# A change to a kernel

A Trainium2 kernel in raw Bass. Each change is traced through the code before it is run; then its result is given, and at the end why.

## The inputs

From the reference program:

~~~python
kernel_name = 'mk_vit_tower_cls_d1_tok_img512_r4_f48026'
~~~

The reference program's inputs, by name, type and shape:

~~~text
x: float32 [8, 512, 64, 2]
cls_tok: float32 [1, 1, 128]
L0_tok_w1: float32 [64, 8]
L0_tok_w2: float32 [64, 8]
L0_tok_w3: float32 [64, 64]
L0_tok_w4: float32 [64, 8]
L0_tok_w5: float32 [64, 8]
L0_tok_w6: float32 [64, 64]
L0_tok_w7: float32 [64, 8]
L0_tok_w8: float32 [64, 8]
L0_tok_w9: float32 [64, 64]
L0_tok_w10: float32 [64, 8]
L0_tok_w11: float32 [64, 8]
L0_tok_w12: float32 [64, 64]
L0_tok_alpha: float32 [1]
L0_tok_gamma: float32 [1]
L0_attn_Wq: float32 [128, 512]
L0_attn_Wk: float32 [128, 512]
L0_attn_rel_content_bias: float32 [1, 8, 1, 64]
L0_ffn_Wr: float32 [128, 8]
L0_ffn_br: float32 [8]
L0_ffn_W1: float32 [8, 128, 512]
L0_ffn_b1: float32 [8, 512]
L0_ffn_W2: float32 [8, 512, 128]
L0_ffn_b2: float32 [8, 128]
~~~

## The kernel

This version passes the check below. Parts that the changes do not touch are left out, as marked.

~~~python
from contextlib import ExitStack
import numpy as np
import concourse.bass as bass
from concourse import mybir
B, L, C = 8, 512, 64
D = 2 * C
DQ = C // 8
ATT = 4
H, DK = 8, 64
DV = D // H
EX, F = 8, 512
P = 128
LT = L // P
FB = F // P
LN_EPS = 1e-5
F32 = mybir.dt.float32
F32R = mybir.dt.float32r
U32 = mybir.dt.uint32
ACT = mybir.ActivationFunctionType
ALU = mybir.AluOpType
AX_X = mybir.AxisListType.X
ROWS = 32
SHIFT = 3 * DQ
VW = C + 2
TOK = B * L + B
TILE = 256
HALF = TILE // P
CAP = -(-TOK // TILE) * TILE
XROWS = EX * CAP + TILE
RW = P + 2
NT = (2 * TOK + EX * (TILE - 1)) // TILE
THR = CAP // TILE
DUMP = TOK
ZROWS = TOK + TILE
FW_B1, FW_W2, FW_B2 = F, F + FB, F + FB + F
FW = FW_B2 + D
FBUF = 3
C_ID, C_SEL, C_HALF, C_IOTA = 0, P, 3 * P, 4 * P
C_MQ, C_MK, C_ONE, C_NHALF = C_IOTA + EX, C_IOTA + EX + 1, C_IOTA + EX + 2, C_IOTA + EX + 3
C_OWN = C_NHALF + 1
C_ONES = C_OWN + ATT
C_W = C_ONES + P
R_LT, R_DOWN, R_ECAP = C_W, C_W + P, C_W + P + EX
R_THR = R_ECAP + EX
R_TRI = R_THR + THR
R_TILE = R_TRI + EX * EX
R_ID = R_TILE + NT
R_DUMP = R_ID + B * LT + 1
R_W = R_DUMP + HALF
def constants():
    c = np.zeros((P, R_W), np.float32)
    c[:, C_ID:C_ID + P] = np.eye(P)
    for h in range(H):
        for part in range(2):
            for d in range(DV):
                c[(h % 4) * 2 * DV + part * DV + d, C_SEL + (h // 4) * P + h * DV + d] = 0.5
    c[:, C_HALF:C_HALF + P] = 0.5 * np.eye(P)
    c[:, C_IOTA:C_IOTA + EX] = np.arange(EX)
    for a in range(ATT):
        r = a * ROWS
        c[r:r + ROWS, C_OWN + a] = 1.0
        c[r + DQ:r + 2 * DQ, C_MQ] = -1.0
        c[r + SHIFT + 1, C_MQ] = -1.0
        c[r + 2 * DQ:r + 3 * DQ, C_MK] = -1.0
        c[r + SHIFT:r + SHIFT + 2, C_MK] = 1.0
        c[r + SHIFT:r + SHIFT + 2, C_ONE] = 1.0
    c[:, C_NHALF] = -0.5
    c[:, C_ONES:C_ONES + P] = 1.0
    p = np.arange(P)
    c[:, R_LT:R_LT + P] = p[:, None] < p[None, :]
    c[:, R_DOWN:R_DOWN + EX] = EX - np.arange(EX)
    c[:, R_ECAP:R_ECAP + EX] = CAP * np.arange(EX)
    c[:, R_THR:R_THR + THR] = TILE * np.arange(THR) + 1
    e = np.arange(EX)
    c[:, R_TRI:R_TRI + EX * EX] = (e[None, :] <= e[:, None]).reshape(1, -1)
    c[:, R_TILE:R_TILE + NT] = np.arange(NT)
    c[:, R_ID:R_ID + B * LT] = P * np.arange(B * LT)[None, :] + p[:, None]
    c[:, R_ID + B * LT] = B * L + p
    c[:, R_DUMP:R_DUMP + HALF] = DUMP + P * np.arange(HALF)[None, :] + p[:, None]
    return c
ELEMENT_KINDS = {"exp": LT, "tanh": 4 * LT}
RING = 4
LAG = 4
W_SLOTS = {"k": 1, "q": 1, "v": 1, "max": 1, "shift": 1, "norm": 1, "exp": 1, "tanh": 1, "ft": 1, "fu": 2, "fy": 1}
M_KINDS = ("xT", "tk", "tq", "g", "mix", "yT", "logits", "rank")
def parse(text):
    steps = []
    for w in text.split():
        k = w.rstrip("0123456789") if w not in ("ln1", "ln2", "top2") else w
        steps.append((k, int(w[len(k):] or 0)))
    return steps
FIRST_HALF = parse("""
    k q v0 setup0 v1 max0 max1 max2 max3 max4 max5 max6 max7 setup1 max8 max9 max10 max11 max12 max13 max14
    max15 setup2 neg shift qshift exp0 exp1 exp2 exp3 setup3 exp4 exp5 exp6 exp7 setup4 exp8 exp9 exp10 exp11
    setup5 exp12 exp13 exp14 exp15
""")
ORDER = parse("""
    norm0 norm1 norm2 norm3 ln1 xT xp k q tk tq v0 g0 v1 g1 tanh0 max0 tanh1 tanh2 max1 tanh3 max2 g2
    tanh4 max3 tanh5 tanh6 g3 tanh7 max4 tanh8 tanh9 tanh10 tanh11 max5 tanh12 tanh13 g4 max6 max7
    tanh14 tanh15 g5 max8 tanh16 tanh17 tanh18 max9 tanh19 g6 max10 tanh20 tanh21
    tanh22 max11 tanh23 g7 tanh24 max12 max13 tanh25 tanh26 tanh27 max14 tanh28 max15
    tanh29 neg tanh30 tanh31 shift qshift mix mid exp0 exp1 exp2 ln2 exp3 exp4 exp5 exp6 yT exp7
    exp8 logits top2 exp9 exp10 exp11 exp12 rank exp13 exp14 exp15
""")
FIRST_KINDS = ("k", "q", "v", "max", "neg", "shift", "qshift", "exp")
CLASS_AT = {"tanh4": "cls0", "tanh7": "clp0 cls1", "tanh12": "cls2", "tanh14": "clp2 cls3", "tanh16": "clp3 cls4",
            "tanh19": "cls5", "tanh22": "clp5 cls6"}
def experts():
    steps = [("ft", 0), ("fu", 0), ("ft", 1)]
    for i in range(NT):
        steps += [("fu", i + 1)] * (i + 1 < NT) + [("ft", i + 2)] * (i + 2 < NT) + [("fy", i)]
    return steps
def plan():
    steps = [(k, i, 0) for k, i in FIRST_HALF]
    for b in range(B):
        for k, i in ORDER:
            if k not in FIRST_KINDS:
                steps.append((k, i, b))
            elif b + 1 < B:
                steps.append((k, i, b + 1))
            if b == B - 1:
                steps += [(ck, ci, B) for ck, ci in parse(CLASS_AT.get(f"{k}{i}", ""))]
    steps.append(("sched", 0, B))
    return steps + [(k, i, B) for k, i in experts()]
def with_uses(steps):
    out, waiting, full = [], [], []
    def use():
        nonlocal full
        u = waiting.pop(0)
        out.extend(full + [("use", u[1], u[2], u[0])])
        full = [("read", u[1], u[2], u[0])] * ((u[1] + 1) % ELEMENT_KINDS[u[0]] == 0)
        if u[0] == "exp":
            out.extend(full)
            full = []
    for s in steps:
        if s[0] in ELEMENT_KINDS:
            out.append(s)
            waiting.append(s)
            if len(waiting) > LAG:
                use()
            continue
        needs = {"norm": "exp", "mix": "tanh"}.get(s[0])
        if needs:
            while any(w[0] == needs and w[2] == s[2] for w in waiting):
                use()
            out.extend(full)
            full = []
        out.append(s)
    while waiting:
        use()
    return out + full
PLAN = with_uses(plan())
def places():
    w, e, m, nw, ne, nm = {}, {}, {}, 0, 0, 0
    for s in PLAN:
        w[s], e[s], m[s] = nw, ne, nm
        nw += W_SLOTS.get(s[0], 0)
        ne += s[0] in ELEMENT_KINDS
        nm += s[0] in M_KINDS
    return w, e, m
W_AT, E_AT, M_AT = places()
def slot(s, j=0):
    return (W_AT[s] + j) % RING
def eslot(s):
    return E_AT[s] % RING
def tile(t):
    return slice(t * P, (t + 1) * P)
def build(nc, A):
    with ExitStack() as ctx:
        def sb(name, shape, dt=F32):
            return ctx.enter_context(nc.sbuf_tensor(name, shape, dt))
        def sem(name):
            return ctx.enter_context(nc.semaphore(name))
        con = sb("con", [P, R_W])
        wqk = sb("wqk", [P, 2 * P])
        wv = sb("wv", [P, ATT * C])
        wr = sb("wr", [P, EX])
        brb = sb("brb", [P, EX])
        ag = sb("ag", [P, 2])
        biasT = sb("biasT", [DK, H])
        clsr = sb("clsr", [B, D])
        clsx = sb("clsx", [B, D])
        hc = sb("hc", [B, D])
        mh, ml = sb("mh", [P, H, P], F32R), sb("ml", [P, H, P], F32R)
        u = sb("u", [P, H])
        rreph, rrepl = sb("rreph", [P, P], F32R), sb("rrepl", [P, P], F32R)
        greph, grepl = sb("greph", [P, P], F32R), sb("grepl", [P, P], F32R)
        kc = sb("kc", [DK, H])
        cc = sb("cc", [P, 24])
        xin = sb("xin", [P, L])
        trnd = sb("trnd", [P, L], F32R)
        kz = sb("kz", [P, ATT, L], F32R)
        kk = sb("kk", [P, L], F32R)
        qs = sb("qs", [P, L], F32R)
        v1h, v1l = sb("v1h", [P, LT * ATT, VW], F32R), sb("v1l", [P, LT * ATT, VW], F32R)
        nm = sb("nm", [P, LT, P])
        e = sb("e", [P, RING, L])
        eh, el = sb("eh", [P, RING, L], F32R), sb("el", [P, RING, L], F32R)
        ot = sb("ot", [P, ATT, L])
        AT = sb("AT", [P, 2, L])
        h1 = sb("h1", [P, 2, LT, D])
        x = sb("x", [P, LT, D])
        xT, yT = sb("xT", [P, 2, L]), sb("yT", [P, L])
        xh, xl = sb("xh", [P, 2, L], F32R), sb("xl", [P, 2, L], F32R)
        vz = sb("vz", [P, 2, LT, H, P], F32R)
        gf = sb("gf", [P, L])
        gh, gl = sb("gh", [P, 2, L], F32R), sb("gl", [P, 2, L], F32R)
        tk, tq = sb("tk", [P, L]), sb("tq", [P, L])
        colc = sb("colc", [P, B])
        sm = sb("sm", [P, 160])
        rows = sb("rows", [P, 2, LT, RW])
        crows = sb("crows", [P, 2, RW])
        pr = sb("pr", [P, 2, LT, EX])
        one = sb("one", [P, 2, LT, EX])
        am = sb("am", [P, LT, EX])
        pre = sb("pre", [P, LT + 1, EX])
        rk = sb("rk", [P, LT, EX])
        rt = sb("rt", [P, 3, LT, EX])
        posu = sb("posu", [P, 2, LT], U32)
        sd = sb("sd", [1, 1024])
        sched = sb("sched", [1, 2 * NT], U32)
        fw = sb("fw", [P, FBUF, FW])
        fr = sb("fr", [P, FBUF, HALF, RW])
        fx = sb("fx", [P, 2, TILE])
        hs = sb("hs", [P, 2, FB, TILE])
        yb = sb("yb", [P, HALF, D])
        ys = sb("ys", [P, 2, HALF, D])
        blank = sb("blank", [P, HALF, RW])
        Xs = nc.dram_tensor("Xs", [XROWS, RW], F32).ap()
        fwd = nc.dram_tensor("fwd", [EX, P, FW], F32).ap()
        Z = nc.dram_tensor("Z", [ZROWS, D], F32).ap()
        W = ctx.enter_context(nc.psum_tensor("W", [P, RING, L], F32))
        AC = ctx.enter_context(nc.psum_tensor("AC", [P, 2, L], F32))
        M = ctx.enter_context(nc.psum_tensor("M", [P, L], F32))
        Y = ctx.enter_context(nc.psum_tensor("Y", [P, L], F32))
        ident = con[:, C_ID:C_ID + P]
        ones = con[:, C_ONES:C_ONES + P]
        wqT, wkT = (ot[0:DK, 2 * k:2 * k + 2, :].rearrange("p a (h d) -> p (a h) d", d=P) for k in range(2))
        m32 = (h1[:, 0, :, :], h1[:, 1, :, :])
        FIRST = ((con[:, 0:C_W], A["consts"][:, 0:C_W]), (wqk[:], A["wqk"]), (wv[:], A["wv"]))
        SMALL = ((wqT, A["wqT"]), (wkT, A["wkT"]), (wr[:], A["wr"]), (brb[:], A["brb"]), (ag[:], A["ag"]),
                 (biasT[:], A["biasT"]), (clsr[:], A["cls"]), (yT[:], A["wk"]), (con[:, C_W:R_W], A["consts"][:, C_W:R_W]))
        first_in, consts_in, xin_ready = sem("first_in"), sem("consts_in"), sem("xin_ready")
        pool_set, blank_ready, blank_done = sem("pool_set"), sem("blank_ready"), sem("blank_done")
        setup_pe, setup_dve, setup_act, setup_pool = sem("setup_pe"), sem("setup_dve"), sem("setup_act"), sem("setup_pool")
        w_ready = sem("w_ready")
        w_read = [sem(f"w_read{i}") for i in range(RING)]
        m_ready, m_read = sem("m_ready"), sem("m_read")
        parts_ready, parts_used = sem("parts_ready"), sem("parts_used")
        e_read = sem("e_read")
        t_read = [sem("t_read0"), sem("t_read1")]
        k_ready, kz_ready = sem("k_ready"), sem("kz_ready")
        rounded, shift_rows, shift_ready, v1_hi = sem("rounded"), sem("shift_rows"), sem("shift_ready"), sem("v1_hi")
        var1_ready, rstd1_ready, var2_ready, rstd2_ready = sem("var1"), sem("rstd1"), sem("var2"), sem("rstd2")
        x_ready, vz_hi, vz_ready, xp_ready = sem("x_ready"), sem("vz_hi"), sem("vz_ready"), sem("xp_ready")
        g_ready, ck_ready, col_ready = sem("g_ready"), sem("ck_ready"), sem("col_ready")
        base_done, cls_base_done = [sem("base_done0"), sem("base_done1")], sem("cls_base_done")
        row_ready, copy_ready = sem("row_ready"), sem("copy_ready")
        logits_ready, ex_ready = sem("logits_ready"), sem("ex_ready")
        route_ready, pos_ready, xs_done = sem("route_ready"), sem("pos_ready"), sem("xs_done")
        cls_pe, cls_dve, cls_act, cls_pool = sem("cls_pe"), sem("cls_dve"), sem("cls_act"), sem("cls_pool")
        sched_ready, fwd_done = sem("sched_ready"), sem("fwd_done")
        fw_in = [sem(f"fw_in{i}") for i in range(FBUF)]
        fr_in = [sem(f"fr_in{i}") for i in range(FBUF)]
        ys_ready, sc_done, out_done = sem("ys_ready"), sem("sc_done"), sem("out_done")
        chain = sem("chain")
        def wait(eng, s, k):
            if k > 0:
                eng.wait_ge(s, k)
        def wait_full(eng, s, j=0):
            wait(eng, w_ready, W_AT[s] + j + 1)
        def wait_read(eng, s, j=0, before=0):
            wait(eng, w_read[slot(s, j)], (W_AT[s] + j) // RING + 1 - before)
        def wait_e(eng, sm_, s, before=0):
            wait(eng, sm_, E_AT[s] + 1 - before)
        def wait_m(eng, s):
            wait(eng, m_ready, M_AT[s] + 1)
        def wait_m_read(eng, s, before=0):
            wait(eng, m_read, M_AT[s] + 1 - before)
        XC, BK, TCC, CCX, T1, LOGIT = 0, 1, 2, 3, 4, 5
        VAR, RSTD, MV, BN = 8, 9, 10, 12
        S_BN, S_MV, S_VE, S_RS = (0, 64), (24, 88), (32, 96), (36, 100)
        S_DEN, S_ST, S_SX, S_SB, S_R = 40, 48, 50, 52, 104
        nhalf = con[:, C_NHALF:C_NHALF + 1]
        urep, rrep, grep = tq[:, 0:P], tk[:, 0:P], tk[:, P:2 * P]
        block = ctx.enter_context(nc.Block())
        @block.sync
        def _(sp):
            for dst, src in FIRST:
                sp.dma_start(dst, src).then_inc(first_in, 16)
            sp.dma_start(xin[:], A["xT"][0]).then_inc(xin_ready, 16)
            for dst, src in SMALL:
                sp.dma_start(dst, src).then_inc(consts_in, 16)
            whole = fwd.rearrange("e p c -> p e c")
            sp.dma_start(whole[:, :, 0:F], A["w1"]).then_inc(fwd_done, 16)
            sp.dma_start(whole[:, :, FW_W2:FW_B2], A["w2"]).then_inc(fwd_done, 16)
            sp.dma_start(whole[:, :, FW_B1:FW_W2], A["b1T"].rearrange("p (e f) -> p e f", f=FB)).then_inc(fwd_done, 16)
            for ex in range(EX):
                sp.dma_start(fwd[ex, :, FW_B2:FW], A["b2"][ex:ex + 1, :].partition_broadcast(P)).then_inc(fwd_done, 16)
            sp.wait_ge(blank_ready, 1)
            for r in range(XROWS // TILE):
                sp.dma_start(Xs[r * TILE:(r + 1) * TILE, :].rearrange("(h p) c -> p h c", p=P), blank[:]
                             ).then_inc(blank_done, 16)
            def load_tile(i):
                k = i % FBUF
                if i >= FBUF:
                    wait_read(sp, ("fy", i - FBUF, B))
                ex = sp.value_load(sched[0:1, i:i + 1], min_val=0, max_val=EX - 1)
                sp.dma_start(fw[:, k, :], fwd[bass.ds(ex, 1), :, :].rearrange("a p c -> p (a c)")
                             ).then_inc(fw_in[k], 16)
                if i >= FBUF:
                    sp.wait_ge(sc_done, 16 * HALF * (i - FBUF + 1))
                row = sp.value_load(sched[0:1, NT + i:NT + i + 1], min_val=0, max_val=EX * CAP)
                sp.dma_start(fr[:, k, :, :], Xs[bass.ds(row, TILE), :].rearrange("(h p) c -> p h c", p=P)
                             ).then_inc(fr_in[k], 16)
            for s in PLAN:
                kind, i, n = s[:3]
                if kind == "v" and i == 1 and n + 1 < B:
                    wait_full(sp, s)
                    sp.dma_start(xin[:], A["xT"][n + 1]).then_inc(xin_ready, 16)
                elif kind == "mid":
                    wait_m_read(sp, ("mix", 0, n))
                    sp.dma_start(Z[n * L:(n + 1) * L, :].rearrange("(t p) d -> p t d", p=P), h1[:, n % 2, :, :]
                                 ).then_inc(base_done[n % 2], 16)
                elif kind == "cls" and i == 2:
                    sp.wait_ge(cls_dve, 2)
                    sp.dma_start(Z[B * L:B * L + B, :], hc[:]).then_inc(cls_base_done, 16)
# ... lines 328 to 341 left out
        def _(pool):
# ... lines 343 to 353 left out
            def rstd(n, k):
                wait(pool, (var1_ready, var2_ready)[k], n + 1)
                g.tensor_tensor(sm[:, S_RS[k]:S_RS[k] + LT], sm[:, S_VE[k]:S_VE[k] + LT], nhalf.to_broadcast([P, LT]),
                                ALU.pow).then_inc((rstd1_ready, rstd2_ready)[k], 1)
            def values(n):
# ... lines 359 to 361 left out
                if n >= 2:
                    wait_m(pool, ("mix", 0, n - 2))
                for lo in range(2):
                    for t in range(LT):
                        xv = x[:, t, :].rearrange("p (k q d) -> p k q d", k=2, q=4)
                        v = vz[:, n % 2, t, :, :].rearrange("p (k q) c -> p k (q c)", k=2)
                        for q in range(4):
                            at = q * P + q * 2 * DV
                            if lo:
                                ins = g.tensor_tensor(v[:, :, at + DV:at + 2 * DV], xv[:, :, q, :],
                                                      v[:, :, at:at + DV], ALU.subtract)
                            else:
                                ins = g.tensor_copy(v[:, :, at:at + DV], xv[:, :, q, :])
                    if lo:
                        ins.then_inc(vz_ready, 1)
# ... lines 377 to 379 left out
            def second_copy(n):
                wait(pool, row_ready, n + 1)
                wait(pool, xs_done, 16 * 2 * LT * n)
                g.tensor_copy(rows[:, 1, :, 0:P], rows[:, 0, :, 0:P])
                ids = con[:, R_ID + n * LT:R_ID + (n + 1) * LT]
                g.tensor_copy(rows[:, 0, :, P:P + 1].rearrange("p t c -> p (t c)").bitcast(U32), ids)
                g.tensor_copy(rows[:, 1, :, P:P + 1].rearrange("p t c -> p (t c)").bitcast(U32), ids
                              ).then_inc(copy_ready, 1)
            def scatter_rows(n):
                wait(pool, copy_ready, n + 1 + (n == B - 1))
                wait(pool, pos_ready, n + 1 + (n == B - 1))
                if n == 0:
                    pool.wait_ge(blank_done, 16 * (XROWS // TILE))
                for k in range(2):
                    for t in range(LT):
                        g.indirect_dma_start(Xs, bass.IndirectOffsetOnAxis(ap=posu[:, k, t:t + 1], axis=0),
                                             rows[:, k, t, :], None).then_inc(xs_done, 16)
            for s in PLAN:
                kind, i, n = s[:3]
                if kind == "setup" and i == 0:
                    pool.wait_ge(setup_pool, 1)
                    g.tensor_tensor(cc[0:B, RSTD:RSTD + 1], cc[0:B, VAR:VAR + 1], nhalf[0:B], ALU.pow
                                    ).then_inc(cls_pool, 1)
                elif kind == "cls" and i == 1:
                    pool.wait_ge(setup_pool, 2)
                    g.tensor_tensor(cc[0:B, RSTD:RSTD + 1], cc[0:B, VAR:VAR + 1], nhalf[0:B], ALU.pow
                                    ).then_inc(cls_pool, 1)
                elif kind == "cls" and i == 2:
                    pool.wait_ge(cls_dve, 2)
                    g.tensor_copy(crows[0:B, 1, 0:P], crows[0:B, 0, 0:P])
                    for k in range(2):
                        ins = g.tensor_copy(crows[0:B, k, P:P + 1].bitcast(U32), con[0:B, R_ID + B * LT:R_ID + B * LT + 1])
                    ins.then_inc(copy_ready, 1)
                elif kind == "cls" and i == 6:
                    pool.wait_ge(copy_ready, B)
                    pool.wait_ge(pos_ready, B)
                    for k in range(2):
                        g.indirect_dma_start(Xs, bass.IndirectOffsetOnAxis(ap=posu[0:B, k, 0:1], axis=0),
                                             crows[0:B, k, :], None).then_inc(xs_done, 16)
                elif kind == "norm" and i == LT - 1:
                    rstd(n, 0)
                elif kind == "ln1":
                    values(n)
                elif kind == "mid":
                    rstd(n, 1)
                elif kind == "ln2":
                    second_copy(n)
                elif kind == "rank":
                    scatter_rows(n)
                elif kind == "k":
# ... lines 430 to 446 left out
        def _(act):
            a = nc.scalar
            act.wait_ge(first_in, 16 * len(FIRST))
            def elements(s):
                kind = s[0]
                k, es = slot(s), eslot(s)
                fn, scale = {"exp": (ACT.Exp, float(DQ) ** -0.5), "tanh": (ACT.Tanh, 0.5)}[kind]
                wait_full(act, s)
                wait_e(act, parts_ready, s, RING)
                a.activation(e[:, es, :], W[:, k, :], fn, scale=scale)
                wait_e(act, parts_used, s, RING)
                a.activation(eh[:, es, :], W[:, k, :], fn, scale=scale).then_inc(w_read[k], 1)
            for s in PLAN:
                kind, i, n = s[:3]
                if kind == "setup" and i == 5:
                    act.wait_ge(setup_dve, 6)
                    a.activation(cc[:, TCC:TCC + 1], cc[:, LOGIT:LOGIT + 1], ACT.Tanh, scale=0.5
                                 ).then_inc(setup_act, 1)
                elif kind == "cls" and i == 4:
                    act.wait_ge(cls_dve, 4)
                    a.activation(pr[0:B, 0, 0, :], rt[0:B, 0, 0, :], ACT.Exp).then_inc(cls_act, 1)
                elif kind in ELEMENT_KINDS:
                    elements(s)
                elif kind == "read":
                    wait_e(act, parts_used, (s[3], i, n))
                    if s[3] == "exp":
                        if i // LT == 0 and n > 0:
                            wait_full(act, ("norm", LT - 1, n - 1))
                        a.copy(ot[0:C + 1, i // LT, :], Y[0:C + 1, :]).then_inc(e_read, 1)
                    else:
                        k = i // (4 * LT)
                        if n > 0:
                            wait_m(act, ("mix", 0, n - 1))
                        a.copy(AT[:, k, :], AC[:, k, :]).then_inc(t_read[k], 1)
                elif kind == "k":
# ... lines 482 to 484 left out
                elif kind == "q":
                    wait_full(act, s)
                    wait_read(act, ("k", 0, n))
                    a.copy(trnd[:], W[:, slot(s), :]).then_inc(rounded, 1)
                elif kind == "shift":
                    wait_full(act, s)
                    a.copy(trnd[:], W[:, slot(s), :]).then_inc(rounded, 1)
                elif kind == "xT":
                    wait_m(act, s)
                    wait(act, col_ready, n - 1)
                    a.activation(xT[:, n % 2, :], M[:], ACT.Identity, accum_out=sm[:, S_SX + n % 2:S_SX + n % 2 + 1]
                                 ).then_inc(m_read, 1)
                elif kind == "tk":
                    wait_m(act, s)
                    a.activation(tk[:], M[:], ACT.Tanh, scale=0.5, bias=cc[:, BK:BK + 1]).then_inc(m_read, 1)
                elif kind == "tq":
                    wait_m(act, s)
                    wait(act, col_ready, n)
                    a.activation(tq[:], M[:], ACT.Tanh, scale=0.5).then_inc(m_read, 1)
                elif kind == "g":
                    wait_m(act, s)
                    wait(act, g_ready, n * H + i)
                    a.activation(gf[:], M[:], ACT.Identity, bias=u[:, i:i + 1]).then_inc(m_read, 1)
                elif kind == "yT":
                    wait_m(act, s)
                    a.copy(yT[:], M[:]).then_inc(m_read, 1)
                elif kind == "logits":
                    wait(act, logits_ready, n + 1)
                    a.activation(pr[:, 0, :, :], rt[:, 0, :, :], ACT.Exp).then_inc(ex_ready, 1)
# ... lines 514 to 525 left out
        def _(dve):
            v = nc.vector
            links = [0]
            def link(ins):
                links[0] += 1
                ins.then_inc(chain, 1)
                dve.wait_ge(chain, links[0])
            def moments(src, tiles, r, bn, mv, ve, signal):
                for t in range(tiles):
                    ins = v.bn_stats(bn[0:r, 6 * t:6 * t + 6], src(t))
                link(ins)
                for t in range(tiles):
                    ins = v.bn_aggr(mv[0:r, 2 * t:2 * t + 2], bn[0:r, 6 * t:6 * t + 6])
                link(ins)
                v.tensor_scalar(ve[0:r, 0:tiles], mv[0:r, 1:2 * tiles:2], LN_EPS, None, ALU.add).then_inc(signal, 1)
            def normalise(src, dst, tiles, r, mv, rs):
                for t in range(tiles):
                    ins = v.tensor_scalar(dst(t), src(t), mv[0:r, 2 * t:2 * t + 1], rs[0:r, t:t + 1],
                                          ALU.subtract, ALU.mult)
                return ins
            def less_maximum(r, T, signal):
                r0_, mxs = rt[0:r, 0, 0:T, :], sm[0:r, S_R:S_R + T]
                link(v.tensor_reduce(mxs, r0_, AX_X, ALU.max))
                v.tensor_tensor(r0_, r0_, mxs.unsqueeze(2).to_broadcast([r, T, EX]), ALU.subtract
                                ).then_inc(signal, 1)
            def top2(r, T, weight):
                p1, p2 = pr[0:r, 0, 0:T, :], pr[0:r, 1, 0:T, :]
                r1_, r2_ = rt[0:r, 1, 0:T, :], rt[0:r, 2, 0:T, :]
# ... lines 554 to 557 left out
                link(v.tensor_tensor(p1, p1, den.unsqueeze(2).to_broadcast([r, T, EX]), ALU.mult))
                for k, p in enumerate((p1, p2)):
                    link(v.tensor_reduce(weight[k], p, AX_X, ALU.max))
                    link(v.tensor_tensor(r1_, p, weight[k].unsqueeze(2).to_broadcast([r, T, EX]), ALU.is_equal))
                    link(v.tensor_tensor(r1_, r1_, down, ALU.mult))
                    link(v.tensor_reduce(den, r1_, AX_X, ALU.max))
                    link(v.tensor_tensor(one[0:r, k, 0:T, :], down, den.unsqueeze(2).to_broadcast([r, T, EX]),
                                         ALU.is_equal))
                    if k == 0:
                        link(v.scalar_tensor_tensor(p2, one[0:r, 0, 0:T, :], -2.0, p1, ALU.mult, ALU.add))
                return v.tensor_tensor(am[0:r, 0:T, :], one[0:r, 0, 0:T, :], one[0:r, 1, 0:T, :], ALU.add)
            def positions(r, T):
                r4 = rt[0:r, 0:2, 0:T, :]
                pos = sm[0:r, S_R:S_R + 2 * T].rearrange("p (k t) -> p k t", k=2)
                for k in range(2):
                    ins = v.tensor_tensor(rt[0:r, k, 0:T, :], one[0:r, k, 0:T, :], rk[0:r, 0:T, :], ALU.mult)
                link(ins)
                link(v.tensor_reduce(pos, r4, AX_X, ALU.add))
                v.tensor_copy(posu[0:r, :, 0:T], pos).then_inc(pos_ready, 1)
            def ecap(r, T):
                return con[0:r, R_ECAP:R_ECAP + EX].unsqueeze(1).to_broadcast([r, T, EX])
            dve.wait_ge(first_in, 16 * len(FIRST))
            dve.wait_ge(pool_set, 1)
            def setup(k):
                if k == 0:
                    dve.wait_ge(consts_in, 16 * len(SMALL))
                    moments(lambda t: clsr[:], 1, B, cc[:, BN:BN + 6], cc[:, MV:MV + 2], cc[:, VAR:VAR + 1], setup_pool)
                    dve.wait_ge(setup_pe, 2)
                    for k in range(2):
# ... lines 587 to 590 left out
                    dve.wait_ge(cls_pool, 1)
                    normalise(lambda t: clsr[:], lambda t: clsx[:], 1, B, cc[:, MV:MV + 2], cc[:, RSTD:RSTD + 1]
                              ).then_inc(setup_dve, 1)
                elif k == 1:
# ... lines 595 to 622 left out
            def class_tokens(k):
                if k == 0:
                    v.tensor_scalar(colc[:], colc[:], cc[:, CCX:CCX + 1], 0.5, ALU.add, ALU.mult).then_inc(cls_dve, 1)
                elif k == 1:
                    dve.wait_ge(cls_pe, 1)
                    link(v.tensor_tensor(hc[:], clsr[:], Y[0:B, 0:P], ALU.add))
                    moments(lambda t: hc[:], 1, B, cc[:, BN:BN + 6], cc[:, MV:MV + 2], cc[:, VAR:VAR + 1], setup_pool)
                elif k == 2:
                    dve.wait_ge(cls_pool, 2)
                    normalise(lambda t: hc[:], lambda t: crows[0:B, 0, 0:P], 1, B, cc[:, MV:MV + 2],
                              cc[:, RSTD:RSTD + 1]).then_inc(cls_dve, 1)
                elif k == 3:
# ... lines 635 to 640 left out
                elif k == 5:
                    dve.wait_ge(cls_act, 1)
                    dve.wait_ge(xs_done, 16 * 2 * LT * (B - 1))
                    top2(B, 1, [crows[0:B, k, P + 1:P + 2] for k in range(2)]).then_inc(cls_dve, 1)
                else:
                    dve.wait_ge(cls_pe, 4)
# ... lines 647 to 678 left out
            def split(s):
                es = eslot(s)
                wait_read(dve, s)
                wait_e(dve, parts_used, s, RING)
                v.tensor_tensor(el[:, es, :], e[:, es, :], eh[:, es, :], ALU.subtract).then_inc(parts_ready, 1)
            for s in PLAN:
                kind, i, n = s[:3]
                if kind == "setup":
                    setup(i)
                elif kind == "cls":
                    class_tokens(i)
                elif kind in ELEMENT_KINDS:
# ... lines 691 to 702 left out
                elif kind == "v":
# ... lines 704 to 708 left out
                    v.tensor_tensor(v1l[:, g8, 0:C], vv, v1h[:, g8, 0:C], ALU.subtract).then_inc(w_read[slot(s)], 1)
                elif kind == "max":
                    t, at = divmod(i, ATT)
                    c0 = at * ROWS + SHIFT
                    wait_full(dve, s)
                    v.tensor_reduce(nm[:, t, c0:c0 + 1], W[:, slot(s), :], AX_X, ALU.max, negate=True
                                    ).then_inc(w_read[slot(s)], 1)
                elif kind == "neg":
                    for k in range(RING):
                        wait_read(dve, ("max", LT * ATT - 1 - k, n))
                    v.tensor_copy(nm[:, :, SHIFT + 1::ROWS], nm[:, :, SHIFT::ROWS]).then_inc(shift_ready, 1)
                elif kind == "qshift":
                    sh = ("shift", 0, n)
                    wait(dve, rounded, 3 * n + 3)
                    v.scalar_tensor_tensor(kk[:], trnd[:], con[:, C_MQ:C_MQ + 1], W[:, slot(sh), :], ALU.mult, ALU.add
                                           ).then_inc(shift_rows, 1)
                    wait(dve, shift_rows, n + 1)
                    v.tensor_tensor(qs[:], qs[:], kk[:], ALU.add).then_inc(w_read[slot(sh)], 1)
                elif kind == "norm":
                    t, h = i, h1[:, n % 2, i, :]
                    wait_full(dve, s)
# ... lines 730 to 744 left out
                    if t == LT - 1:
                        moments(lambda t: h1[:, n % 2, t, :], LT, P, sm[:, S_BN[0]:], sm[:, S_MV[0]:], sm[:, S_VE[0]:],
                                var1_ready)
                elif kind == "ln1":
                    wait(dve, rstd1_ready, n + 1)
                    normalise(lambda t: h1[:, n % 2, t, :], lambda t: x[:, t, :], LT, P, sm[:, S_MV[0]:], sm[:, S_RS[0]:]
                              ).then_inc(x_ready, 1)
                elif kind == "xp":
                    wait_m_read(dve, ("xT", 0, n))
                    link(v.tensor_copy(xh[:, n % 2, :], xT[:, n % 2, :]))
                    v.tensor_tensor(xl[:, n % 2, :], xT[:, n % 2, :], xh[:, n % 2, :], ALU.subtract).then_inc(xp_ready, 1)
                    sx, sb_ = (sm[:, k + n % 2:k + n % 2 + 1] for k in (S_SX, S_SB))
                    link(v.tensor_tensor(sb_, sx, cc[:, XC:XC + 1], ALU.add))
                elif kind == "tk":
                    wait_m_read(dve, s)
                    v.tensor_scalar(tk[:], tk[:], cc[:, XC:XC + 1], sm[:, S_SB + n % 2:S_SB + n % 2 + 1], ALU.mult, ALU.add
                                    ).then_inc(ck_ready, 1)
                elif kind == "tq":
                    wait_m_read(dve, s)
                    links[0] += 1
                    v.tensor_tensor_reduce(out=tq[:], in0=tq[:], in1=xT[:, n % 2, :], scale=1.0, scalar=0.0, op0=ALU.mult,
                                           op1=ALU.add, accum_out=sm[:, S_ST:S_ST + 1]).then_inc(chain, 1)
                    dve.wait_ge(chain, links[0])
# ... lines 768 to 771 left out
                elif kind == "g":
                    wait_m_read(dve, s)
                    if i >= 2:
                        wait_full(dve, ("tanh", (i - 1) * LT - 1, n))
                    link(v.tensor_copy(gh[:, i % 2, :], gf[:]))
                    v.tensor_tensor(gl[:, i % 2, :], gf[:], gh[:, i % 2, :], ALU.subtract).then_inc(g_ready, 1)
                elif kind == "mid":
                    wait_m(dve, ("mix", 0, n))
                    hf = h1[:, n % 2, :, :].rearrange("p t d -> p (t d)")
                    v.tensor_tensor(hf, M[:], hf, ALU.add).then_inc(m_read, 1)
                    wait_m_read(dve, ("mix", 0, n))
                    moments(lambda t: h1[:, n % 2, t, :], LT, P, sm[:, S_BN[1]:], sm[:, S_MV[1]:], sm[:, S_VE[1]:],
                            var2_ready)
                elif kind == "ln2":
                    wait(dve, rstd2_ready, n + 1)
                    wait(dve, xs_done, 16 * 2 * LT * n)
                    normalise(lambda t: h1[:, n % 2, t, :], lambda t: rows[:, 0, t, 0:P], LT, P, sm[:, S_MV[1]:],
                              sm[:, S_RS[1]:]).then_inc(row_ready, 1)
                elif kind == "logits":
                    wait_m(dve, s)
                    v.tensor_tensor(rt[:, 0, :, :], M[:, 0:LT * EX].rearrange("p (t e) -> p t e", e=EX),
                                    brb[:].unsqueeze(1).to_broadcast([P, LT, EX]), ALU.add).then_inc(m_read, 1)
                    wait_m_read(dve, s)
                    less_maximum(P, LT, logits_ready)
                elif kind == "top2":
                    wait(dve, ex_ready, n + 1)
                    if n == B - 1:
                        dve.wait_ge(xs_done, 16 * (2 * LT * n + 2))
                    link(top2(P, LT, [rows[:, k, :, P + 1] for k in range(2)]))
                    for t in range(LT):
                        ins = v.tensor_tensor(pre[:, t + 1, :], pre[:, t, :], am[:, t, :], ALU.add)
                        if t < LT - 1:
                            link(ins)
                    ins.then_inc(route_ready, 1)
                elif kind == "rank":
                    wait_m(dve, s)
                    if n == B - 1:
# ... lines 809 to 832 left out
        def _(pe):
            mm, tr = nc.tensor.matmul, nc.tensor.transpose
            def setup(k):
# ... lines 836 to 847 left out
                elif k == 2:
                    pe.wait_ge(setup_dve, 3)
                    for h in range(H):
                        ins = mm(M[0:DK, h:h + 1], yT[:, h * DK:(h + 1) * DK], cc[:, XC:XC + 1], start=True, stop=True)
                    ins.then_inc(setup_pe, 1)
                elif k == 3:
# ... lines 854 to 879 left out
            def three(out, a, b, start, stop):
                mm(out, a[0], b[0], start=start, stop=False)
                mm(out, a[0], b[1], start=False, stop=False)
                return mm(out, a[1], b[0], start=False, stop=stop)
            def use(s):
                kind, i, n = s
                es = eslot(s)
                wait_e(pe, parts_ready, s)
                h, l_ = eh[:, es, :], el[:, es, :]
                if kind == "exp":
                    at, t = divmod(i, LT)
                    if t == 0:
                        wait(pe, e_read, ATT * n + at)
                    g = t * ATT + at
                    ins = three(Y[0:C + 1, :], (v1h[:, g, 0:C + 1], v1l[:, g, 0:C + 1]), (h, l_), t == 0, t == LT - 1)
                else:
# ... lines 896 to 904 left out
            for s in PLAN:
                kind, i, n = s[:3]
                if kind == "use":
                    use((s[3], i, n))
                    continue
                for j in range(W_SLOTS.get(kind, 0)):
                    wait_read(pe, s, j, before=1)
                if kind in W_SLOTS:
# ... lines 913 to 927 left out
                elif kind == "v":
                    for k in range(2):
                        ins = mm(w[:, k * ATT * C:(k + 1) * ATT * C], xin[:, tile(2 * i + k)], wv[:], start=True, stop=True)
                    ins.then_inc(w_ready, 1)
                elif kind == "max":
                    t, at = divmod(i, ATT)
                    if i == 0:
                        wait(pe, kz_ready, n + 1)
                        wait_read(pe, ("q", 0, n))
                    mm(w, qs[:, tile(t)], kz[:, at, :], start=True, stop=True).then_inc(w_ready, 1)
                elif kind == "shift":
                    wait(pe, shift_ready, n + 1)
                    for t in range(LT):
                        ins = mm(w[:, tile(t)], nm[:, t, :], ident, start=True, stop=True)
                    ins.then_inc(w_ready, 1)
                elif kind == "exp":
                    at, t = divmod(i, LT)
                    if i == 0:
                        wait_read(pe, ("shift", 0, n))
                        wait_read(pe, ("v", 1, n))
                    mm(w, kz[:, at, tile(t)], qs[:], start=True, stop=True).then_inc(w_ready, 1)
                elif kind == "norm":
                    wait(pe, e_read, ATT * (n + 1))
                    for at in range(ATT):
                        ins = tr(w[:, at * (C + 1):(at + 1) * (C + 1)], ot[0:C + 1, at, tile(i)], ident[0:C + 1, 0:C + 1])
                    ins.then_inc(w_ready, 1)
                elif kind == "xT":
                    wait(pe, x_ready, n + 1)
                    for t in range(LT):
                        ins = tr(M[:, tile(t)], x[:, t, :], ident)
                    ins.then_inc(m_ready, 1)
                elif kind == "tk":
                    wait(pe, xp_ready, n + 1)
                    three(M[:], (rreph[:], rrepl[:]), xa, True, True).then_inc(m_ready, 1)
                elif kind == "tq":
                    three(M[:], (greph[:], grepl[:]), xa, True, True).then_inc(m_ready, 1)
                elif kind == "g":
                    three(M[:], (mh[:, i, :], ml[:, i, :]), xa, True, True).then_inc(m_ready, 1)
                elif kind == "tanh":
                    h, t = divmod(i, LT)
                    wait(pe, g_ready, n * H + h + 1)
                    three(w, (xa[0][:, tile(t)], xa[1][:, tile(t)]), (gh[:, h % 2, :], gl[:, h % 2, :]), True, True
                          ).then_inc(w_ready, 1)
                elif kind == "mix":
                    for k in range(2):
                        wait(pe, t_read[k], n + 1)
                    wait(pe, ck_ready, n + 1)
                    for t in range(LT):
                        mm(M[:, tile(t)], AT[:, 0, tile(t)], con[:, C_SEL:C_SEL + P], start=True, stop=False)
                        mm(M[:, tile(t)], AT[:, 1, tile(t)], con[:, C_SEL + P:C_SEL + 2 * P], start=False, stop=False)
                        ins = mm(M[:, tile(t)], tk[:, tile(t)], con[:, C_HALF:C_HALF + P], start=False, stop=True)
                    ins.then_inc(m_ready, 1)
                elif kind == "yT":
                    wait(pe, row_ready, n + 1)
                    for t in range(LT):
                        ins = tr(M[:, tile(t)], rows[:, 0, t, 0:P], ident)
                    ins.then_inc(m_ready, 1)
                elif kind == "logits":
                    wait_m_read(pe, ("yT", 0, n))
                    for t in range(LT):
                        ins = mm(M[:, t * EX:(t + 1) * EX], yT[:, tile(t)], wr[:], start=True, stop=True)
                    ins.then_inc(m_ready, 1)
                elif kind == "rank":
                    wait(pe, route_ready, n + 1)
                    own = pre[:].rearrange("p t e -> p (t e)")
# ... lines 993 to 1018 left out
def kernel(**inputs):
# ... lines 1020 to 1023 left out
    def tok(k):
        return i[f"L0_tok_w{k}"]
    wqk, wv = np.zeros((D, 2 * P), f4), np.zeros((D, ATT * C), f4)
    for a, (q, k, v, sq, sk) in enumerate(((1, 2, 3, 0, 0), (4, 5, 6, 0, 1), (7, 8, 9, 1, 1), (10, 11, 12, 1, 0))):
        for rep in range(3):
            c0 = a * ROWS + rep * DQ
            wqk[sq * C:(sq + 1) * C, c0:c0 + DQ] = tok(q)
            wqk[sk * C:(sk + 1) * C, P + c0:P + c0 + DQ] = tok(k)
        wv[sk * C:(sk + 1) * C, a * C:(a + 1) * C] = tok(v)
    xT = i["x"].transpose(0, 3, 2, 1).reshape(B, D, L)
    Wq, Wk = i["L0_attn_Wq"], i["L0_attn_Wk"]
    W1, W2, b1, b2 = i["L0_ffn_W1"], i["L0_ffn_W2"], i["L0_ffn_b1"], i["L0_ffn_b2"]
    arrays = {
# ... lines 1037 to 1048 left out
        "biasT": i["L0_attn_rel_content_bias"].reshape(H, DK).T,
        "cls": np.broadcast_to(i["cls_tok"].reshape(1, D), (B, D)),
        "xT": np.concatenate([xT, xT[-1:]]),
        "w1": W1.transpose(1, 0, 2),
        "w2": W2.reshape(EX, FB, P, D).transpose(2, 0, 1, 3).reshape(P, EX, F),
# ... lines 1054 to 1056 left out
    A = {k: nc.dram_tensor(f"in_{k}", a.shape, F32, kind="ExternalInput").ap() for k, a in arrays.items()}
    A["out"] = nc.dram_tensor("out_0", (B, L + 1, D), F32, kind="ExternalOutput").ap()
    build(nc, A)
    r = _run(nc, [{f"in_{k}": a for k, a in arrays.items()}], core_ids=[0])
    return r.results[0]["out_0"]
~~~

## The check

Each version is built for the chip and then run in the instruction-level simulator with its race detector on. The run must end, and the outputs must be finite and agree with the reference within bounds. A version can fail by a data race, a semaphore race, a deadlock, NaN or inf, wrong values, a read of memory that it has not written, or a refusal by the build. The simulator fills memory that was never written with NaN and refuses most reads of bytes that still belong to an earlier tile.

## Change 1, to the kernel above

~~~diff
--- before.py
+++ after.py
@@ -92,34 +92,46 @@
 FIRST_HALF = parse("""
     k q v0 setup0 v1 max0 max1 max2 max3 max4 max5 max6 max7 setup1 max8 max9 max10 max11 max12 max13 max14
     max15 setup2 neg shift qshift exp0 exp1 exp2 exp3 setup3 exp4 exp5 exp6 exp7 setup4 exp8 exp9 exp10 exp11
-    setup5 exp12 exp13 exp14 exp15
+    setup5 exp12 exp13 exp14 exp15 norm0 norm1 norm2 norm3 ln1 xT xp
 """)
-ORDER = parse("""
-    norm0 norm1 norm2 norm3 ln1 xT xp k q tk tq v0 g0 v1 g1 tanh0 max0 tanh1 tanh2 max1 tanh3 max2 g2
-    tanh4 max3 tanh5 tanh6 g3 tanh7 max4 tanh8 tanh9 tanh10 tanh11 max5 tanh12 tanh13 g4 max6 max7
-    tanh14 tanh15 g5 max8 tanh16 tanh17 tanh18 max9 tanh19 g6 max10 tanh20 tanh21
-    tanh22 max11 tanh23 g7 tanh24 max12 max13 tanh25 tanh26 tanh27 max14 tanh28 max15
-    tanh29 neg tanh30 tanh31 shift qshift mix mid exp0 exp1 exp2 ln2 exp3 exp4 exp5 exp6 yT exp7
-    exp8 logits top2 exp9 exp10 exp11 exp12 rank exp13 exp14 exp15
+TOKENS = parse("""
+    k q v0 v1 max0 max1 max2 max3 max4 max5 max6 max7 max8 max9 max10 max11 max12 max13 max14 max15 neg shift qshift
+    exp0 exp1 exp2 exp3 exp4 exp5 exp6 exp7 exp8 exp9 exp10 exp11 exp12 exp13 exp14 exp15
+    norm0 norm1 norm2 norm3 ln1 xT xp
 """)
-FIRST_KINDS = ("k", "q", "v", "max", "neg", "shift", "qshift", "exp")
-CLASS_AT = {"tanh4": "cls0", "tanh7": "clp0 cls1", "tanh12": "cls2", "tanh14": "clp2 cls3", "tanh16": "clp3 cls4",
-            "tanh19": "cls5", "tanh22": "clp5 cls6"}
+HEADS = parse("""
+    tk tq g0 g1 tanh0 tanh1 tanh2 tanh3 g2 tanh4 tanh5 tanh6 tanh7 g3 tanh8 tanh9 tanh10 tanh11
+    g4 tanh12 tanh13 tanh14 tanh15 g5 tanh16 tanh17 tanh18 tanh19 g6 tanh20 tanh21 tanh22 tanh23
+    g7 tanh24 tanh25 tanh26 tanh27 tanh28 tanh29 tanh30 tanh31 mix
+""")
+ROUTE = parse("mid ln2 yT logits top2 rank")
+CLASS = parse("cls0 clp0 cls1 cls2 clp2 cls3 clp3 cls4 cls5 clp5 cls6")
+LENGTH = {"k": 1.0, "q": 1.0, "v": 1.2, "max": 0.7, "neg": 1.0, "shift": 1.0, "qshift": 2.0, "exp": 1.2, "norm": 2.0,
+          "ln1": 4.0, "xT": 2.0, "xp": 2.0, "tk": 0.7, "tq": 1.0, "g": 1.0, "tanh": 1.2, "mix": 3.0, "mid": 4.0,
+          "ln2": 4.0, "yT": 2.0, "logits": 3.0, "top2": 5.0, "rank": 3.0, "cls": 3.0, "clp": 1.0}
 def experts():
     steps = [("ft", 0), ("fu", 0), ("ft", 1)]
     for i in range(NT):
         steps += [("fu", i + 1)] * (i + 1 < NT) + [("ft", i + 2)] * (i + 2 < NT) + [("fy", i)]
     return steps
+def weave(*streams):
+    timed = []
+    for k, (steps, n, start, end) in enumerate(streams):
+        total, at = sum(LENGTH[s[0]] for s in steps), 0.0
+        for s in steps:
+            timed.append((start + (end - start) * at / total, k, (*s, n)))
+            at += LENGTH[s[0]]
+    return [s for _, _, s in sorted(timed, key=lambda x: x[:2])]
 def plan():
     steps = [(k, i, 0) for k, i in FIRST_HALF]
     for b in range(B):
-        for k, i in ORDER:
-            if k not in FIRST_KINDS:
-                steps.append((k, i, b))
-            elif b + 1 < B:
-                steps.append((k, i, b + 1))
-            if b == B - 1:
-                steps += [(ck, ci, B) for ck, ci in parse(CLASS_AT.get(f"{k}{i}", ""))]
+        streams = [(ROUTE, b - 1, 0.0, 0.5)] * (b > 0) + [(HEADS, b, 0.0, 1.0)]
+        if b + 1 < B:
+            streams.append((TOKENS, b + 1, 0.0, 0.97))
+        if b == B - 1:
+            streams.append((CLASS, B, 0.1, 0.9))
+        steps += weave(*streams)
+    steps += [(k, i, B - 1) for k, i in ROUTE]
     steps.append(("sched", 0, B))
     return steps + [(k, i, B) for k, i in experts()]
 def with_uses(steps):
~~~

### Trace

1. The hunk, in order.
 - FIRST_HALF gains `norm0..3 ln1 xT xp` for image 0.
 - ORDER, FIRST_KINDS and CLASS_AT go. TOKENS, HEADS, ROUTE, CLASS and the LENGTH table come in.
 - `weave` merges streams by a time estimate. `plan` weaves ROUTE(b-1), HEADS(b), TOKENS(b+1) and, at b=7, CLASS. ROUTE(7) follows the loop.
 - No buffer, bank, shape or instruction changes. W_AT, E_AT and M_AT are recomputed from the new PLAN. Touched by reordering: W ring, M, Y, AC, h1, x, xT, xh/xl, vz, gh/gl, rows, rt/pr, posu, and their semaphores.

2. Python side. Every woven kind (k, q, v, max, neg, shift, qshift, exp, norm, ln1, xT, xp, tk, tq, g, tanh, mix, mid, ln2, yT, logits, top2, rank, cls, clp) has a LENGTH. `(*s, n)` gives the triple that `places` and the engines expect. The sort key `x[:2]` is time then stream, and stable sorting keeps each stream in order. Each image gets every step once: image 0 tokens come from FIRST_HALF, images 1..7 from b=0..6, and ROUTE 0..6 from b=1..7 with 7 appended.

3. Times. The HEADS total is 0.7+1+8+38.4+3=51.1, so tanh31 is at 46.9/51.1=0.918 and mix at 0.941. The TOKENS total is 54.8 scaled by 0.97: norm0 0.687, ln1 0.828, xT 0.899, xp 0.935. The ROUTE total is 21 over 0.5: mid 0, ln2 0.095, yT 0.190, logits 0.238, top2 0.310, rank 0.429. At time 0 the tie puts mid(b-1) first, then tk(b), then k(b+1).

4. Can M deadlock, since mix(b) is read only at mid(b), now in the next weave? After mix(b) at 0.941 nothing else in that weave uses M, because xT(b+1) is at 0.899. The next M writer is tk(b+1), and mid(b) precedes it by the tie rule. For b=7, `steps += [(k, i, B - 1) for k, i in ROUTE]` puts mid(7) next. The M counter stays serial: the thresholds are M_AT+1 and each reader is a step before the next writer.

5. Does norm(b+1) overwrite h1 while ROUTE(b-1), of the same parity, needs it? mid(b-1) and ln2(b-1) sit at 0 and 0.095, norm0(b+1) at 0.687, all on DVE. The store in SP's `mid` increments `base_done[n % 2]`, a pair kept by parity. The wait against it would be in left-out norm lines (730 to 744), so it is not seen here. While norm(b+1) runs, ROUTE(b) still needs h1[b%2], which is the other half. At b=0, norm(1) writes half 1 while mid(0) is pending on half 0.

6. x, xT, xh/xl. xT(b+1) now runs before mix(b). ACT waits `col_ready, n - 1`, that is b, met by tq(b-1). That was the last reader of xT[(b+1)%2] and comes earlier. xp(b+1) writes xh/xl[(b+1)%2], last read by the tanh matmuls of b-1. DVE has already passed `wait_m(dve, ("mix", 0, n))` for mix(b-1) in mid(b-1), and the Trainium skill says matmuls complete in program order on PE. x is single: for ln1's own write of it, ln1(b+1) waits rstd1_ready, which Pool issues after values(b) in its program, and the transposes of x(b) were drained before xp(b), which precedes. The Pool tail is the same chain as before: the TOKENS sequence around ln1 is cyclically what ORDER had.

7. vz. values(b+1) runs at 0.828 of weave b and waits `("mix", 0, n - 2)`, which is mix(b-1). It is already complete and follows every tanh use of the same half, because `with_uses` drains waiting tanh before mix. A wait on mix(b) would have been a cycle; n-2 avoids it.

8. sm columns. mid uses 64..103, norm uses 24..39, S_DEN is 40, S_ST 48, S_SX/S_SB 50..53 by parity, S_R from 104. tk(b) reads S_SB+b%2; xp(b+1) writes the other. Disjoint.

9. gh/gl. For g2, `wait_full(dve, ("tanh", (i - 1) * LT - 1, n))` names tanh3, which HEADS places before g2. Likewise g3/tanh7, g4/tanh11, g5/tanh15, g6/tanh19, g7/tanh23. g0 and g1 have no wait, yet DVE passes mid(b), and so mix(b), before g0(b+1). No forward wait appears.

10. W ring. A slot is released in its own step, except shift, which is released at qshift. Could four W users fall between them? The gap is 0.97/54.8=0.0177 and tanh spacing is 1.2/51.1=0.0235, so at most one tanh (and perhaps a g, which uses M). PE never needs the shift slot back before qshift. At max0 `wait_read(pe, ("q", 0, n))` names an earlier step, as do exp0's waits on shift and v1.

11. Element ring. `elements` waits parts_used for s-4, whose use immediately follows s in PLAN; PE fills s without waiting for ACT on s, then runs use(s-4), whose split precedes. norm drains all exp of its image and flushes reads before PE waits `e_read, ATT * (n + 1)`. Tanh reads wait for mix(n-1), always earlier. Y and AC accumulations are in separate banks, so interleaved exp and tanh groups do not clear each other's bits. The body of the tanh use is left out, but its element order within an image is unchanged.

12. Class stream, b=7: cls0 0.100, clp0 0.196, cls1 0.228, cls2 0.324, clp2 0.420, cls3 0.452, clp3 0.548, cls4 0.580, cls5 0.676, clp5 0.772, cls6 0.804. Does it collide with ROUTE(6) on rt, pr, one, am or posu? rank(6) at 0.429 precedes cls3, and cls0..cls2 printed lines use colc, hc, cc and crows. cls0 needs colc complete, and tq(7) is at 0.014. No exp exists in this weave, so Y is idle.

13. Counts there. copy_ready: ln2(6) gives 7, cls2 gives 8; scatter_rows(6) needs 7, cls6 needs 8. Both increments come from Pool in order. pos_ready: rank(6) gives 7, cls6 8, rank(7) 9, and scatter_rows(7) waits 9. cls5 waits xs_done 16·8·7=896, all from scatters 0..6, before cls6 adds two. top2(7) waits 928=896+32. The counts match the new order.

14. First weave. tk(0) comes before k(1), where k(1) used to be first. tk reads rreph and XC from setup, all in FIRST_HALF before norm0, and waits `xp_ready, n + 1`. The setup aliases in ot, h1, tk and tq are finished by setup5 as before.

15. Weighing. Every printed wait names an earlier plan step or the same one, save the two slack cases of steps 10 and 11, which close. The riskiest new access is norm/ln1/xT/xp(b+1) running ahead of mix(b). The parity buffers, `values`' n-2 wait and `col_ready, n - 1` cover it. The remaining doubt is the unseen norm, k and tanh-use lines. The forecast is a pass.

Verdict before the run: it passes the check (chance of passing: 86 in 100).

### Result

The version passed the check. It also gave the right result on a Trainium2 chip.

## Why change 1 passed

A near version deadlocked:

~~~text
DeadlockException: Deadlock detected!
simulate(): machine quiescent with 16 timeline(s) still parked — deadlock:
  Core 0: ACT waits for PE, PE waits for ACT.
  Core 0: ACT is stuck at I-2787 (Activation, kernel.py:513): m_ready (Sem115) is 13 and must b
~~~

From that version to this one:

~~~diff
--- before.py
+++ after.py
@@ -126,9 +126,7 @@
     steps = [(k, i, 0) for k, i in FIRST_HALF]
     for b in range(B):
-        streams = [(HEADS, b, 0.0, 1.0)]
+        streams = [(ROUTE, b - 1, 0.0, 0.5)] * (b > 0) + [(HEADS, b, 0.0, 1.0)]
         if b + 1 < B:
             streams.append((TOKENS, b + 1, 0.0, 0.97))
-        if b > 0:
-            streams.append((ROUTE, b - 1, 0.0, 0.5))
         if b == B - 1:
             streams.append((CLASS, B, 0.1, 0.9))
~~~

The fragile place is the start of each weave. M is one buffer: `mix(b-1)` fills it, and DVE frees it only in `mid(b-1)` with `v.tensor_tensor(hf, M[:], hf, ALU.add).then_inc(m_read, 1)`. The next M writer is `tk(b)`. All three streams begin at 0.0, and `sorted(timed, key=lambda x: x[:2])` breaks the tie by stream index. Listing ROUTE first therefore puts `mid(b-1)` before `tk(b)`.

The near version lists ROUTE last, so `tk(1)` comes before `mid(0)`. M fills up to then are xT(0), tk(0), tq(0), eight g, xT(1) and mix(0): 13. For `tk(1)`, M_AT is 13, so ACT needs `m_ready` at 14. The message shows it at 13 on an Activation, which fits exactly.

PE likely waits for M to be read after mix(0); that line is left out. DVE, in its own program order, is likely at `wait_m_read(dve, s)` of tk(1), which needs ACT's increment, and so never reaches mid(0). The message names only ACT and PE; the missing read belongs to DVE, whose `m_read` increments are shared with ACT.

The deciding rule comes from the code: each engine follows PLAN in order, so M's reader must precede its next writer there wherever the reading engine waits on that fill in the writer's step, as DVE likely does at `tk`. The old ORDER had `mix mid` adjacent.

The trace in hindsight. Steps 3 and 4 decided it: the tie rule puts mid(b-1) before tk(b), and mix(b) is the last M writer of its weave.

Step 7 goes too far in "A wait on mix(b) would have been a cycle": no printed wait before mix(b) depends on what Pool does from values(b+1) on, so by the printed lines such a wait would only hold Pool back.

Step 8 is false in "norm uses 24..39": with `S_BN` at 0 and 6 columns for each of 4 tiles, norm uses 0..39. It is still disjoint from 64..103.

Step 11 is false in "whose use immediately follows s in PLAN": after a drain at norm or mix, that use stands before s. The wait closes either way.

Steps 5, 6, 10, 11 and 12 rest partly on left-out lines: the `base_done` wait, the `col_ready` increment, the k, q and norm slot releases, the tanh use and the class steps. The pass, in the simulator and on the chip, shows no fault there on the runs made.

To carry over. When a static plan is rewoven from several streams, check the order at equal times: for each single buffer, the engine that releases it must reach that release before any wait of its own that depends on the refill.
